# A change to a kernel

A Trainium2 kernel in raw Bass. Each change is traced through the code before it is run; then its result is given, and at the end why.

## The inputs

From the reference program:

~~~python
kernel_name = 'mk_early_fusion_d1_tok_img768_r4_c45caa'
~~~

The reference program's inputs, by name, type and shape:

~~~text
x: float32 [8, 3, 96, 96]
txt: float32 [8, 128, 192]
L0_tok_W_lin: float32 [192, 768]
L0_tok_b_lin: float32 [192]
L0_attn_w_qkv: float32 [576, 192]
L0_attn_b_qkv: float32 [576]
L0_attn_w_proj: float32 [192, 192]
L0_attn_b_proj: float32 [192]
L0_ffn_switch_w: float32 [192, 8]
L0_ffn_switch_b: float32 [8]
L0_ffn_w1: float32 [8, 192, 768]
L0_ffn_b1: float32 [8, 768]
L0_ffn_w2: float32 [8, 768, 192]
L0_ffn_b2: float32 [8, 192]
~~~

## The kernel

This version passes the check below. Parts that the changes do not touch are left out, as marked.

~~~python
import concourse.bass as bass
from concourse import mybir
from contextlib import ExitStack
B, CH, IMG, PATCH = 8, 3, 96, 16
D = 192
NIMG = (IMG // PATCH) ** 2
NTXT = 128
N = NIMG + NTXT
TOK = B * N
P = 128
T = -(-TOK // P)
LAST = TOK - (T - 1) * P
PD = CH * PATCH * PATCH
KC = PD // P
H, HD = 12, 16
HG, HQ = 3, 4
DC = D // 2
QKV = 3 * D
EXP, F = 8, 768
CAP = int(1.25 * TOK / EXP)
SLOTS = CAP + CAP % 2
SD = D + 2
NOBODY = 1e6
HALF = SLOTS // 2
FC = F // P
KR = N - P
EB = 3
ET = -(-B // EB)
EPS = 1.1920928955078125e-07
LNEPS = 1e-5
# ... lines 31 to 38 stand in the diff
    return P * t // N
def batches(t):
    return (P * t + rows(t) - 1) // N - first_batch(t) + 1
def pieces(b, lo, hi):
# ... lines 43 to 49 left out
C_ID, C_PAR, C_SEL, C_LOW, C_BSEL, C_EXP = 0, P, P + TOK, P + TOK + HG * N, 2 * P + TOK + HG * N, 2 * P + TOK + HG * N + 2 * T
C_TOK = C_EXP + T * EXP
C_END = C_TOK + T
def fusion_kernel(nc, x, wlin, blin, txt, wqkv, bqkv, bproj, sww, swb, w1, b1, w2, b2, consts, out):
    f32, bf16, i16, u16, u32 = (mybir.dt.float32, mybir.dt.bfloat16, mybir.dt.int16, mybir.dt.uint16,
# ... lines 55 to 57 left out
    AX = mybir.AxisListType
    ctx = ExitStack()
    with ctx:
        def sb(name, shape, dt=f32):
            return ctx.enter_context(nc.sbuf_tensor(name, shape, dt))[:]
# ... lines 63 to 67 left out
        slots = dram("slots", (EXP * SLOTS, SD), f32)
# ... lines 69 to 71 left out
        ident = cst[:, C_ID:C_ID + P]
# ... lines 73 to 77 left out
        ident_b = sb("ident_b", [P, P], bf16)
        sel_b = sb("sel_b", [P, HG * N], bf16)
        h = sb("h", [P, T, D])
        xT = sb("xT", [DC, 2, TOK])
        wprojT = sb("wprojT", [DC, 2, D], bf16)
        proj_scale = sb("proj_scale", [P, D])
        bproj_b = sb("bproj_b", [P, D])
        swb_b = sb("swb_b", [P, EXP])
# ... lines 86 to 92 stand in the diff
        std = sb("std", [P, T])
        rstd = sb("rstd", [P, T])
        ymax = sb("ymax", [P, T])
        ymin = sb("ymin", [P, T])
        rmax = sb("rmax", [P, T * H])
        gcol = sb("gcol", [P, 2])
        gred = sb("gred", [P, 2])
        sc = sb("sc", [P, 64])
        S = sb("S", [P, 2, H])
        lg = sb("lg", [P, 6, T, EXP])
        onehot = sb("onehot", [P, T, EXP], bf16)
        rt = sb("rt", [P, 8, T])
        slot = sb("slot", [P, T], u32)
        whose = sb("whose", [HALF, EXP, 2], u32)
        empty = sb("empty", [HALF, 16, SD])
        ones = sb("ones", [1, P])
        w1_a = sb("w1_a", [DC, HE, 2, F])
        w2_a = sb("w2_a", [P, HE, FC, D])
        def cutter(name, words):
            whole, at = sb(name, [P, words]), [0]
            def cut(n, dt=f32):
                if n is None:
                    at[0] = 0
                    return None
                assert at[0] + n <= words, (name, at, n)
                v = whole[:, at[0]:at[0] + n]
                at[0] += n
                return v if dt == f32 else v.bitcast(dt)
            return cut
        cut = cutter("attn", 3 * HG * TOK // 2 + 2 * B * D // 2 + T * P // 2)
# ... lines 123 to 129 left out
        G = cut(T * TOK // 2, bf16).rearrange("p (t n) -> p t n", n=TOK)
        cut(None)
        xeT = cut(2 * 2 * SLOTS).rearrange("p (k c n) -> p k c n", k=2, c=2)
        hT = cut(2 * FC * SLOTS).rearrange("p (k f n) -> p k f n", k=2, f=FC)
        oe = cut(2 * 2 * D).rearrange("p (k a d) -> p k a d", k=2, a=2)
        NB2 = EXP - HE
        cut = cutter("region", 18432)
        xn = cut(T * D).rearrange("p (t d) -> p t d", d=D)
        y = cut(T * QKV).rearrange("p (t c) -> p t c", c=QKV)
        yint = cut(T * QKV // 2, i16).rearrange("p (t c) -> p t c", c=QKV)
        emb_w = cut(KC * D).rearrange("p (c e) -> p c e", e=D)
        blin_b = cut(D)
        emb = cut(ET * D).rearrange("p (t e) -> p t e", e=D)
# ... lines 143 to 145 left out
        wqkvT = cut(2 * QKV).rearrange("p (c o) -> p c o", c=2)[0:DC]
        qk2 = y.rearrange("p t c -> p (t c)")[:, 0:T * 2 * D].bitcast(bf16).rearrange("p (t k c) -> p t k c", t=T, k=2 * HG)
        cut(None)
        bufs = {}
        for k in range(2):
            for n, words, dt in (("m", UW // 2, i16), ("q", UW // 2, i16), ("r", UW // 2, i16), ("pw", UW // 2, i16),
                                 ("x", UW // 2, u16), ("w", UW, f32), ("e", UW, f32)):
# ... lines 153 to 158 stand in the diff
        cut(None)
# ... lines 160 to 166 stand in the diff
        obuf_w = cut(T * D)
        obuf = obuf_w.rearrange("p (t d) -> p t d", d=D)
        cut(None)
        nm = cut(T * H)
# ... lines 171 to 175 left out
        cut = cutter("xf", T * SD)
        xs = cut(T * SD).rearrange("p (t d) -> p t d", d=SD)
        xf = xs[:, :, 0:D]
        cut(None)
        oint = cut(T * D // 2, i16).rearrange("p (t d) -> p t d", d=D)
# ... lines 181 to 183 left out
        wproj_n = sb("wproj_n", [DC, 2, D], bf16)
        ps = ctx.enter_context(nc.psum_tensor("ps", [P, 8 * 512], f32))
        def bank(k, n=1):
            return ps[:, 512 * k:512 * (k + n)]
        def bankb(k, n=1):
            return ps[:, 512 * k:512 * (k + n)].bitcast(bf16)
        def w1_of(e):
# ... lines 191 to 197 stand in the diff
                 "cmp_ok cnt_mm cnt_ok cntT_mm slot_ok xeT_mm xeT_ok h_mm h_ok oe_mm oe_ok out_ok dve_order act_order cst_b pool_made clamp_ok q_done pw_ok y2_sum o_first nb_free clamp_at half_b qx_done x_done pow_done tie_ok lt_ok le_ok whose_ok").split()
        s = {n: sem(n) for n in names}
        block = ctx.enter_context(nc.Block())
        text = [(b, pc) for b in range(B) for pc in pieces(b, NIMG, N)]
        image = [(b // EB, NIMG * (b % EB) + pc[2], pc) for b in range(B) for pc in pieces(b, 0, NIMG)]
# ... lines 203 to 205 left out
        def _(sp):
            def load(dst, src, what):
                sp.dma_start(dst, src).then_inc(s[what], 16)
            load(patches, x, "emb_in")
            load(emb_w, wlin, "emb_in")
            load(blin_b[0:1], blin.partition_broadcast(1), "emb_in")
            load(cst[:, :], consts, "cst_in")
            load(bqkv_b, bqkv.partition_broadcast(P), "bias_in")
            load(bproj_b[:, :], bproj.partition_broadcast(P), "bias_in")
            load(swb_b[:, :], swb.partition_broadcast(P), "bias_in")
            load(sww_s[:, :, :], sww, "bias_in")
# ... lines 217 to 232 stand in the diff
            sp.wait_ge(s["v_out"], 32)
            vb = v_dram.rearrange("(b n) c -> n b c", n=N)
            load(vmain.rearrange("p b u d -> p b (u d)"), vb[0:P], "v_in")
            sp.wait_ge(s["v_zero"], 2)
            for b in range(B):
                for g in range(HG):
                    load(vrest[KR * g:KR * (g + 1), b, :, HD * g:HD * (g + 1)],
                         vb[P:N, b, :].rearrange("n (j g d) -> n j g d", j=HQ, g=HG)[:, :, g, :], "v_in")
            sp.wait_ge(s["p_ok"], 2 * T)
            sp.wait_ge(s["inv_ok"], T)
# ... lines 243 to 254 stand in the diff
            pool.memset(ones, 1.0).then_inc(s["pool_zero"], 1)
            pool.memset(y[:, T - 1, :], 0.0).then_inc(s["pool_zero"], 1)
            pool.memset(lg, 0.0).then_inc(s["pool_zero"], 1)
            pool.memset(onehot, 0.0).then_inc(s["pool_zero"], 1)
            pool.memset(rmax, 0.0).then_inc(s["pool_zero"], 1)
            pool.memset(empty, 0.0).then_inc(s["pool_made"], 1)
            pool.wait_ge(s["pool_made"], 1)
            pool.memset(empty[:, :, D:D + 1], NOBODY).then_inc(s["pool_zero"], 1)
            pool.memset(vrest, 0.0).then_inc(s["v_zero"], 1)
# ... lines 264 to 274 stand in the diff
                pool.tensor_scalar(bufs["pw", k][:, 0:n], q, -128.0, 127.0 * 128.0, ALU.mult, ALU.add).then_inc(s["pw_ok"], 1)
            for t in range(T):
                R = rows(t)
                pool.wait_ge(s["y2_ok"], t + 1)
                pool.tensor_tensor(obuf[0:R, t, :], obuf[0:R, t, :], bproj_b[0:R, :], ALU.add).then_inc(s["y2_sum"], 1)
            pool.wait_ge(s["zeroed"], 16)
            pool.wait_ge(s["slot_ok"], 1)
            pool.wait_ge(s["xf_ok"], T + 2)
            for t in range(T):
                pool.indirect_dma_start(out=slots, out_offset=bass.IndirectOffsetOnAxis(ap=slot[0:rows(t), t:t + 1], axis=0),
                                        in_=xs[0:rows(t), t, :], in_offset=None, bounds_check=EXP * SLOTS - 1,
                                        oob_is_err=False).then_inc(s["scat"], 16)
            pool.wait_ge(s["stored"], 16 * T)
            pool.wait_ge(s["whose_ok"], 1)
            for e in range(EXP):
                pool.wait_ge(s["oe_ok"], 2 * (e + 1))
                for a in range(2):
                    pool.indirect_dma_start(out=out, out_offset=bass.IndirectOffsetOnAxis(ap=whose[0:HALF, e, a:a + 1], axis=0),
                                            in_=oe[0:HALF, e % 2, a, :], in_offset=None, bounds_check=TOK - 1, oob_is_err=False,
                                            compute_op=ALU.add).then_inc(s[("oe_out0", "oe_out1")[e % 2]], 16)
            pool.wait_ge(s["oe_out0"], 16 * EXP)
            pool.wait_ge(s["oe_out1"], 16 * EXP)
# ... lines 297 to 312 left out
        def _(pe):
            mm = nc.tensor.matmul
            tr = nc.tensor.transpose
            pe.wait_ge(s["emb_in"], 48)
            for j in range(ET):
                n = min(EB, B - EB * j) * NIMG
                if j == 0:
                    pe.wait_ge(s["pool_zero"], 2)
# ... lines 321 to 324 left out
                last.then_inc(s["emb_mm"], 1)
            pe.wait_ge(s["wdeq_ok"], 1)
            pe.wait_ge(s["cst_in"], 16)
# ... lines 328 to 331 left out
            last.then_inc(s["wT_mm"], 1)
            pe.wait_ge(s["wproj_ok"], 1)
# ... lines 334 to 341 left out
            last.then_inc(s["wT_mm"], 1)
            pe.wait_ge(s["wT_ok"], 3)
            def turn(t, src, ready, banks=(0, 1)):
# ... lines 345 to 348 left out
                last.then_inc(s["xnT_mm"], 1)
            def qkv(t):
                R = rows(t)
                pe.wait_ge(s["xT_ok"], t + 1)
                if t >= 3:
                    pe.wait_ge(s["y_ok"], t - 2)
# ... lines 355 to 358 left out
                last.then_inc(s["qkv_mm"], 1)
            for t in range(T + 1):
                if t < T:
                    if t >= 2:
                        pe.wait_ge(s["xT_ok"], t - 1)
# ... lines 364 to 366 left out
            def global_stat(n):
                pe.wait_ge(s["g_col"], n)
                for a in range(2):
                    last = tr(bank(7)[:, P * a:P * (a + 1)], gcol[:, a:a + 1].to_broadcast([P, P]), ident)
                last.then_inc(s["g_T"], 1)
            global_stat(1)
            for t in range(T):
                R = rows(t)
                pe.wait_ge(s["qkv_int"], 2 if t < TQ else 4)
                for k, name, ok in ((0, "qT_mm", "q_ok"), (1, "kT_mm", "k_ok")):
                    if t >= 2:
                        pe.wait_ge(s[ok], t - 1)
                    for g in range(HG):
                        last = tr(bankb(2 * k + t % 2)[:, P * g:P * g + R], qk2[0:R, t, HG * k + g, :], ident_b[0:R, 0:R])
                    last.then_inc(s[name], 1)
            for t in range(T):
                R = rows(t)
                pe.wait_ge(s["pair_ok"], 1 if t < TQ - 1 else 2)
# ... lines 385 to 398 left out
            def scores(t):
                if t >= 1:
                    pe.wait_ge(s["m_ok"], t)
# ... lines 402 to 424 left out
            def attend(t):
                b, nb_, R = first_batch(t), batches(t), rows(t)
                pe.wait_ge(s["pT_ok"], t + 1)
                if t == 0:
                    pe.wait_ge(s["v_in"], 16 * (1 + HG * B))
                if t >= 2:
                    pe.wait_ge(s["o_ok"], t - 1)
# ... lines 432 to 473 left out
            for t in range(T + 1):
                if t < T:
                    pe.wait_ge(s["xT_ok"], T + max(t - 3, 0))
                    turn(t, xf, ("xf_ok", t + 1), (0, 1, 3, 4))
                if t >= 1:
                    u, R = t - 1, rows(t - 1)
                    pe.wait_ge(s["xT_ok"], T + u + 1)
                    for c in range(2):
                        last = mm(bank(2)[0:R, EXP * u:EXP * (u + 1)], xT[:, c, P * u:P * u + R], sww_s[:, c, :],
                                  start=(c == 0), stop=(c == 1))
            last.then_inc(s["lg_mm"], 1)
            pe.wait_ge(s["p_col"], 1)
            for t in range(T):
                R = rows(t)
                last = tr(bank(3, 3)[:, P * t:P * t + R], rt[0:R, 2, t:t + 1].to_broadcast([R, P]), ident[0:R, 0:R])
            last.then_inc(s["prow_mm"], 1)
            for t in range(T):
# ... lines 491 to 508 stand in the diff
                    for a in range(2):
# ... lines 510 to 520 stand in the diff
                    for c in range(2):
                        last = mm(bank(2 + 3 * (e % 2) + f // 2)[:, SLOTS * (f % 2):SLOTS * (f % 2 + 1)],
                                  w1_of(e)[:, c, P * f:P * (f + 1)], xeT[0:DC, e % 2, c, :], start=(c == 0), stop=(c == 1))
                    if f % 2:
                        last.then_inc(s["h_mm"], 1)
# ... lines 526 to 543 stand in the diff
            A = nc.scalar.activation
            act.dma_start(wall, wqkv).then_inc(s["w_in"], 16)
            for j in range(ET):
# ... lines 547 to 556 stand in the diff
                  bank(3 + 2 * c, 2).rearrange("p (a o) -> p a o", a=2)[0:DC, :, 0:QKV // 2], ACT.Copy).then_inc(s["wT_ok"], 1)
# ... lines 558 to 572 stand in the diff
                lo = P * t
                for b in range(first_batch(t), first_batch(t) + batches(t)):
                    hi = min(N * (b + 1), P * t + rows(t))
                    last = A(kT[:, :, lo:hi],
                             bankb(2 + t % 2)[:, 0:HG * P].rearrange("p (g n) -> p g n", g=HG)[:, :, lo - P * t:hi - P * t],
# ... lines 578 to 583 stand in the diff
            def distance(t):
                act.wait_ge(s["s_mm"], t + 1)
                if t == 0:
                    act.wait_ge(s["v_out"], 32)
                if t >= 2:
                    act.wait_ge(s["r_ok"], t - 1)
                m = bufs["m", t % 2][:, 0:units(t) * N]
                if t < T - 1:
                    m = m.rearrange("p (a c) -> p a c", a=4)
                A(m, scores_view(t, 0), ACT.Relu, scale=sc[:, 20:21]).then_inc(s["m_ok"], 1)
            def square(t):
# ... lines 595 to 600 left out
                A(bufs["w", t % 2][:, 0:n], bufs["r", t % 2][:, 0:n], ACT.Square, bias=sc[:, 27:28]).then_inc(s["w_ok"], 1)
            def invert(t):
                act.wait_ge(s["e_ok"], t + 1)
                e = bufs["e", t % 2][:, 0:units(t) * N]
                A(e, e, ACT.Ln).then_inc(s["act_order"], 1)
                act.wait_ge(s["act_order"], t + 1)
                A(e, e, ACT.Exp, scale=-1.0).then_inc(s["inv_ok"], 1)
            def keep_probs(t):
# ... lines 609 to 613 left out
                A(probsT[0:HG * KR, H:H + k, :].rearrange("p u n -> p (u n)"),
                  bankb(4, 2)[0:HG * KR, P * H:P * (H + k)], ACT.Copy).then_inc(s["pT_ok"], 1)
            def first_of_out(t):
                R = rows(t)
                act.wait_ge(s["o_mm"], t + 1)
                A(obuf[0:R, t, :], bank(6 + t % 2)[0:R, 0:D], ACT.Copy, scale=batch_sel[0:R, t, 0:1]).then_inc(s["o_first"], 1)
# ... lines 620 to 631 left out
                    invert(i - 1)
            for t in range(T):
                R = rows(t)
# ... lines 635 to 650 stand in the diff
                        act.wait_ge(s["h_mm"], 3 * e + f // 2 + 1)
                        if e >= 2:
                            act.wait_ge(s["oe_mm"], e - 1)
                    last = A(hT[:, e % 2, f, :], bank(2 + 3 * (e % 2) + f // 2)[:, SLOTS * (f % 2):SLOTS * (f % 2 + 1)],
# ... lines 655 to 658 left out
        def _(dve):
            v = nc.vector
            made = {n: 0 for n in names}
            def done(ins, what="dve_order"):
                made[what] += 1
                ins.then_inc(s[what], 1)
                dve.wait_ge(s[what], made[what])
            dve.wait_ge(s["w_in"], 16)
# ... lines 667 to 676 left out
            for o in range(8):
                v.tensor_scalar(wdeq[:, o, :], wall[:, o, :], wst[:, o, 3:4], MAGIC, ALU.mult, ALU.add).then_inc(s["dve_order"], 1)
                made["dve_order"] += 1
            dve.wait_ge(s["dve_order"], made["dve_order"])
            for o in range(6):
                v.tensor_scalar(wdeq[:, o, :], wdeq[:, o, :], MAGIC, wst[:, o, 4:5], ALU.subtract, ALU.min).then_inc(s["dve_order"], 1)
# ... lines 683 to 685 left out
            last.then_inc(s["wproj_ok"], 1)
            dve.wait_ge(s["dve_order"], made["dve_order"])
            for o in range(6):
                last2 = v.tensor_scalar(wdeq[:, o, :], wdeq[:, o, :], wst[:, o, 2:3], None, ALU.mult)
            last2.then_inc(s["wdeq_ok"], 1)
# ... lines 691 to 718 stand in the diff
                                     bank(2 + 2 * (t % 3), 2).rearrange("p (a c) -> p a c", a=2)[0:R, :, 0:QKV // 2],
                                     bqkv_b[0:R].rearrange("p (a c) -> p a c", a=2), ALU.add), "y_ok")
# ... lines 721 to 728 stand in the diff
                dve.wait_ge(s["g_T"], made["g_T"])
                done(v.tensor_reduce(gred, bank(7)[:, 0:2 * P].rearrange("p (a n) -> p a n", a=2), AX.X, ALU.max))
                scale, ratio, top, inverse = (sc[:, at + k:at + k + 1] for k in range(4))
                done(v.tensor_scalar(gred, gred, 0.0, None, ALU.max))
                done(v.tensor_tensor(scale, gred[:, 0:1], gred[:, 1:2], ALU.add))
                done(v.tensor_scalar(scale, scale, 1.0 / 255.0 if kappa is None else kappa255, EPS, ALU.mult, ALU.max))
                if kappa is None:
                    done(v.reciprocal(ratio, scale))
                else:
                    done(v.reciprocal(inverse, scale))
                    done(v.tensor_scalar(ratio, inverse, kappa, None, ALU.mult))
                done(v.scalar_tensor_tensor(top, gred[:, 1:2], -1.0, ratio, ALU.mult, ALU.mult))
# ... lines 741 to 751 stand in the diff
                v.tensor_tensor(qT[:, :, P * t:P * t + R],
                                bankb(t % 2)[:, 0:HG * P].rearrange("p (g n) -> p g n", g=HG)[:, :, 0:R],
                                parity[:, P * t:P * t + R].unsqueeze(1).to_broadcast([P, HG, R]), ALU.mult).then_inc(s["q_ok"], 1)
                if t == TQ - 1 or t == T - 1:
                    b0, b1 = (0, PB) if t == TQ - 1 else (PB, B - 1)
                    dve.wait_ge(s["k_ok"], t + 1)
                    v.tensor_tensor(kpair[:, :, b0 * N:b1 * N], kT[:, :, b0 * N:b1 * N], kT[:, :, (b0 + 1) * N:(b1 + 1) * N],
                                    ALU.add).then_inc(s["pair_ok"], 1)
            sy = sc[:, 0:1]
# ... lines 761 to 763 left out
            for t in range(T):
# ... lines 765 to 769 left out
                v.tensor_reduce(ymin[:, t:t + 1], view, AX.XY if t < T - 1 else AX.X, ALU.min).then_inc(s["s0_read"], 1)
            dve.wait_ge(s["s0_read"], T)
            quantiser(4, rmax, ymin, sc[:, 8:9], sc[:, 9:10])
            dve.wait_ge(s["v_zero"], 2)
            done(v.tensor_scalar(nm, rmax, sc[:, 5:6], MAGIC, ALU.mult, ALU.add))
            v.tensor_scalar(sc[:, 20:21], sc[:, 5:6], -1.0, None, ALU.mult).then_inc(s["dve_order"], 1)
# ... lines 776 to 779 left out
            part = [nb_parts.rearrange("p t (j c) -> p t j c", j=HQ)[:, :, :, k:k + 7:3] for k in range(3)]
# ... lines 781 to 796 left out
            done(v.tensor_scalar(sc[:, 21:22], sc[:, 15:16], -1.0, None, ALU.mult))
            done(v.reciprocal(sc[:, 22:23], sc[:, 21:22]))
            done(v.tensor_scalar(sc[:, 23:24], sc[:, 22:23], 0.5, -0.5, ALU.mult, ALU.add))
            done(v.tensor_scalar(sc[:, 27:28], sc[:, 16:17], 0.5, None, ALU.mult), "half_b")
            done(v.tensor_scalar(sc[:, 28:29], sc[:, 27:28], sc[:, 27:28], -1.0, ALU.mult, ALU.mult))
            done(v.tensor_tensor(sc[:, 28:29], sc[:, 28:29], sc[:, 17:18], ALU.add))
            dve.wait_ge(s["nbT_mm"], 1)
# ... lines 804 to 810 stand in the diff
                                ALU.mult, ALU.add).then_inc(s["q_done"], 1)
            def times(t):
                k, n = t % 2, units(t) * N
# ... lines 814 to 816 left out
                v.tensor_scalar(bufs["r", k][:, 0:n], bufs["q", k][:, 0:n], sc[:, 21:22], None, ALU.mult).then_inc(s["qx_done"], 1)
            def rest(t):
# ... lines 819 to 821 left out
                v.tensor_tensor(r, r, bufs["m", k][:, 0:n], ALU.subtract).then_inc(s["r_ok"], 1)
# ... lines 823 to 835 left out
            def ratios(t):
                k, u = t % 2, units(t)
                dve.wait_ge(s["inv_ok"], t + 1)
                v.tensor_tensor(bufs["x", k][:, 0:u * N].rearrange("p (u n) -> p u n", n=N),
                                bufs["e", k][:, 0:u * N].rearrange("p (u n) -> p u n", n=N),
                                S[:, k, 0:u].unsqueeze(2).to_broadcast([P, u, N]), ALU.mult).then_inc(s["x_done"], 1)
# ... lines 842 to 855 left out
            def second_of_out(t):
                R = rows(t)
                dve.wait_ge(s["o_first"], t + 1)
                if batches(t) == 2:
                    v.scalar_tensor_tensor(obuf[0:R, t, :], bank(6 + t % 2)[0:R, D:2 * D], batch_sel[0:R, t, 1:2],
# ... lines 861 to 866 stand in the diff
                if i < T:
                    quotient(i)
                if e is not None:
# ... lines 870 to 878 left out
                if e is not None:
                    exps(e, range(8, 12))
                if x is not None:
# ... lines 882 to 891 stand in the diff
            for t in range(T):
# ... lines 893 to 904 stand in the diff
            def wide(col):
                return rt[:, col, :].unsqueeze(2).to_broadcast([P, T, EXP])
            for t0, t1, R in ((0, T - 1, P), (T - 1, T, LAST)):
                done(v.tensor_tensor(L[0][0:R, t0:t1], bank(2)[0:R, EXP * t0:EXP * t1].rearrange("p (t e) -> p t e", e=EXP),
                                     swb_b[0:R, :].unsqueeze(1).to_broadcast([R, t1 - t0, EXP]), ALU.add))
            done(v.tensor_reduce(rt[:, 0, :], L[0], AX.X, ALU.max))
# ... lines 911 to 920 left out
            v.tensor_copy(xs[:, :, D + 1], rt[:, 2, :]).then_inc(s["xf_ok"], 1)
# ... lines 922 to 926 left out
            def below(t):
                R, hi = rows(t), P * t + rows(t)
                v.tensor_scalar(G[0:R, t, 0:hi], prow[0:R, 0:hi], rt[0:R, 2, t:t + 1], None, ALU.is_lt).then_inc(s["lt_ok"], 1)
            def ties(t):
# ... lines 931 to 933 left out
                v.tensor_tensor(G[0:R, t, lo:hi], G[0:R, t, lo:hi], tie[0:R, lo:hi], ALU.add).then_inc(s["cmp_ok"], 1)
            for t in range(T):
                below(t)
                if t < T - 1:
                    v.tensor_scalar(G[:, t, P * (t + 1):], prow[:, P * (t + 1):], rt[:, 2, t:t + 1], None,
                                    ALU.is_le).then_inc(s["le_ok"], 1)
# ... lines 940 to 946 stand in the diff
            done(v.tensor_reduce(rt[:, 4, :], L[5], AX.X, ALU.add))
            done(v.tensor_scalar(rt[:, 5, :], rt[:, 4, :], float(CAP), 1e6, ALU.is_ge, ALU.mult))
            done(v.tensor_scalar(rt[:, 6, :], rt[:, 3, :], float(EXP), float(SLOTS), ALU.add, ALU.mult))
            done(v.tensor_tensor(rt[:, 5, :], rt[:, 5, :], rt[:, 4, :], ALU.add))
            done(v.tensor_tensor(slot[:, :], rt[:, 5, :], rt[:, 6, :], ALU.add), "slot_ok")
            done(v.tensor_scalar(rt[:, 7, :], rt[:, 4, :], float(CAP), None, ALU.is_ge))
            done(v.tensor_tensor(rt[:, 7, :], rt[:, 7, :], rt[:, 2, :], ALU.mult))
            for t in range(T):
# ... lines 955 to 979 stand in the diff
    p = np.arange(P)
    c[p, C_ID + p] = 1.0
    tok = np.arange(TOK)
    c[:, C_PAR:C_PAR + TOK] = ((p[:, None] // HD) % 2 == (tok[None, :] // N) % 2)
    for j in range(HQ):
# ... lines 985 to 1029 left out
~~~

## The check

Each version is built for the chip and then run in the instruction-level simulator with its race detector on. The run must end, and the outputs must be finite and agree with the reference within bounds. A version can fail by a data race, a semaphore race, a deadlock, NaN or inf, wrong values, a read of memory that it has not written, or a refusal by the build. The simulator fills memory that was never written with NaN and refuses most reads of bytes that still belong to an earlier tile. The race detector takes semaphore waits and drains, with what follows from them, as order. Queue order serves between TensorE's matmuls and transposes, except in the row-tile case below; on another engine it does not order a compute instruction's write after an earlier compute instruction's read, whatever the distance. It also counts as data races, when nothing orders them, two engines on one PSUM bank and 32-partition quadrant, reads included; two matmuls from different row tiles of one tiling mode into one bank and quadrant; and two Pool instructions in which different Q7 cores both read or both write the same 16 partitions, the cores being counted from each operand's start partition. A wait on an engine's compute instruction covers its earlier compute instructions. Most reads of SBUF or PSUM bytes last written under another tensor's name are refused, padding included.

## Change 1, to the kernel above

~~~diff
--- before.py
+++ after.py
@@ -31,8 +31,13 @@
 MAGIC = 1.5 * 2.0 ** 23
 PSCALE = 2.0 ** 111
 RSCALE = (4.0 / 3.0) * (1.0 - 2.0 ** -9 * (1.0 - 2.0 ** -9)) * 2.0 ** 112
+LNT = ((0, EB * N // P), (EB * N // P, 2 * EB * N // P), (2 * EB * N // P, T))
+assert ET == 3
 TQ = T // 2 + 1
 PB = P * TQ // N - 1
+YT = (0, 2, 4, 6, 8)
+Y2T = tuple(t + 1 for t in YT[1:])
+DC0 = 3
 def rows(t):
     return P if t < T - 1 else LAST
 def first_batch(t):
@@ -86,7 +91,6 @@
         sww_s = sb("sww_s", [DC, 2, EXP])
         probsT = sb("probsT", [P, 16, P], bf16)
         b1_s = sb("b1_s", [P, EXP, FC])
-        b2_s = sb("b2_s", [EXP, D])
         stat = sb("stat", [P, T, 6])
         mv = sb("mv", [P, T, 2])
         var = sb("var", [P, T])
@@ -153,6 +157,7 @@
                 bufs[n, k] = cut(words, dt)
         cut(None)
         w1_b = cut(NB2 * 2 * F).rearrange("p (e c f) -> p e c f", e=NB2, c=2)
+        b2_s = cut(EXP * D).rearrange("p (e d) -> p e d", e=EXP)
         w2_b = cut(NB2 * FC * D).rearrange("p (e c d) -> p e c d", e=NB2, c=FC)
         cut = cutter("share", EXP * 2 * SD)
         patches = cut(KC * B * NIMG).rearrange("p (c n) -> p c n", c=KC)
@@ -160,7 +165,6 @@
         oT = cut(TOK, bf16).rearrange("p (c n) -> p c n", c=2)[0:DC]
         cut(None)
         prow = cut(TOK)
-        cnt = cut(TOK)[0:EXP]
         cut(None)
         xe = cut(EXP * 2 * SD).rearrange("p (e a d) -> p e a d", e=EXP, a=2)
         cut = cutter("obuf", T * D)
@@ -191,7 +195,7 @@
             return w1_a[:, e] if e < HE else w1_b[0:DC, e - HE]
         def w2_of(e):
             return w2_a[:, e] if e < HE else w2_b[:, e - HE]
-        names = ("cst_in emb_in w_in bias_in txt_in h_in ffn_in ffn_in2 zeroed v_out v_in v_zero xe_in oe_out0 oe_out1 scat gath stored "
+        names = ("yint_ok v_int h_in0 h_in1 h_in2 xe_first oe_read cst_in emb_in w_in bias_in txt_in h_in ffn_in ffn_in2 zeroed v_out v_in v_zero xe_in oe_out0 oe_out1 scat gath stored "
                  "pool_zero emb_mm emb_sb var_ok std_ok xn_ok xnT_mm xT_ok wdeq_ok wproj_ok wT_mm wT_ok qkv_mm y_ok g_col g_T qkv_int "
                  "qT_mm kT_mm q_ok k_ok pair_ok s0_mm s0_read nb_ok nbT_mm nbT_ok s_mm m_ok r_ok w_ok e_ok inv_ok p_ok "
                  "pT_mm pT_ok o_mm o_ok obf_ok oT_mm oT_ok pr_mm y2_ok xf_ok lg_mm lg_ok ex_ok p_col prow_mm prow_ok "
@@ -217,16 +221,15 @@
             sp.wait_ge(s["pool_zero"], 1)
             for b, (t, r, n, k) in text:
                 load(h[r:r + k, t, :], txt[b, n - NIMG:n - NIMG + k, :], "txt_in")
-            for j, n, (t, r, m, k) in image[0::2]:
+            for j, n, (t, r, m, k) in image:
                 sp.wait_ge(s["emb_sb"], j + 1)
-                load(h[r:r + k, t, :], emb[n:n + k, j, :], "h_in")
+                load(h[r:r + k, t, :], emb[n:n + k, j, :], ("h_in0", "h_in1", "h_in2")[j])
             sp.wait_ge(s["pool_zero"], 7)
             load(slots.rearrange("(p a) d -> p a d", p=HALF), empty, "zeroed")
             load(w1_a[:, :, :, :], w1[:, 0:HE], "ffn_in")
             load(w2_a[:, :, :, :], w2[:, 0:HE], "ffn_in")
             load(b1_s[:, :, :], b1, "ffn_in")
-            load(b2_s[:, :], b2, "ffn_in")
-            sp.wait_ge(s["qkv_int"], 5)
+            sp.wait_ge(s["v_int"], 1)
             vint = yint.bitcast(bf16)
             load(v_dram[0:(T - 1) * P, :].rearrange("(t p) c -> p t c", p=P), vint[:, 0:T - 1, 2 * D:], "v_out")
             load(v_dram[(T - 1) * P:, :], vint[0:LAST, T - 1, 2 * D:], "v_out")
@@ -243,12 +246,14 @@
             sp.wait_ge(s["pT_mm"], T)
             load(w1_b[0:DC], w1[:, HE:], "ffn_in2")
             load(w2_b, w2[:, HE:], "ffn_in2")
+            load(b2_s, b2.partition_broadcast(P), "ffn_in2")
             for t in range(T):
                 sp.wait_ge(s["out_ok"], t + 1)
                 load(out[P * t:P * t + rows(t), :], h[0:rows(t), t, :], "stored")
             sp.wait_ge(s["scat"], 16 * T)
             for e in range(EXP):
-                load(xe[0:HALF, e], slots[e * SLOTS:(e + 1) * SLOTS, :].rearrange("(a p) d -> p a d", a=2), "xe_in")
+                load(xe[0:HALF, e], slots[e * SLOTS:(e + 1) * SLOTS, :].rearrange("(a p) d -> p a d", a=2),
+                     "xe_first" if e == 0 else "xe_in")
         @block.gpsimd
         def _(pool):
             pool.memset(h[:, T - 1, :], 0.0).then_inc(s["pool_zero"], 1)
@@ -264,11 +269,12 @@
             pool.memset(obuf_w, 0.0).then_inc(s["v_zero"], 1)
             for t in range(T):
                 k, n = t % 2, units(t) * N
-                pool.wait_ge(s["m_ok"], t + 1)
-                if t == 0:
+                m, q = bufs["m", k][:, 0:n], bufs["q", k][:, 0:n]
+                if t == DC0:
                     pool.wait_ge(s["clamp_at"], 1)
-                m, q = bufs["m", k][:, 0:n], bufs["q", k][:, 0:n]
-                pool.tensor_scalar(m, m, sc[:, 24:25], None, ALU.min).then_inc(s["clamp_ok"], 1)
+                if t >= DC0:
+                    pool.wait_ge(s["m_ok"], t + 1)
+                    pool.tensor_scalar(m, m, sc[:, 24:25], None, ALU.min).then_inc(s["clamp_ok"], 1)
                 pool.wait_ge(s["q_done"], t + 1)
                 if t >= 2:
                     pool.wait_ge(s["e_ok"], t - 1)
@@ -491,18 +497,13 @@
                 R = rows(t)
                 pe.wait_ge(s["cmp_ok"], t + 1)
                 pe.wait_ge(s["le_ok"], min(t + 1, T - 1))
-                for c in range(3):
-                    w = min(512, TOK - 512 * c)
-                    last = mm(bank(c)[0:EXP, 0:w], onehot[0:R, t, :], G[0:R, t, 512 * c:512 * c + w],
-                              start=(t == 0), stop=(t == T - 1))
+                for i in range(T):
+                    last = mm(bank(6)[0:rows(i), EXP * i:EXP * (i + 1)], G[0:R, t, P * i:P * i + rows(i)], onehot[0:R, t, :],
+                              start=(t == 0), stop=True, skip_group_check=(t > 0))
             last.then_inc(s["cnt_mm"], 1)
-            pe.wait_ge(s["cnt_ok"], 1)
-            for t in range(T):
-                R = rows(t)
-                last = tr(bank(6)[0:R, EXP * t:EXP * (t + 1)], cnt[:, P * t:P * t + R], ident[0:EXP, 0:EXP])
-            last.then_inc(s["cntT_mm"], 1)
-            def expert_in(e):
-                pe.wait_ge(s["xe_in"], 16 * EXP)
+            def expert_turn(e):
+                if e <= 1:
+                    pe.wait_ge(s["xe_first" if e == 0 else "xe_in"], 16 if e == 0 else 16 * (EXP - 1))
                 if e >= 1:
                     pe.wait_ge(s["xeT_ok"], e)
                 for c in range(2):
@@ -510,11 +511,12 @@
                         last = tr(bank(0)[0:DC, SLOTS * c + HALF * a:SLOTS * c + HALF * (a + 1)],
                                   xe[0:HALF, e, a, DC * c:DC * (c + 1)], ident[0:HALF, 0:HALF])
                 last.then_inc(s["xeT_mm"], 1)
+            def expert_in(e):
                 pe.wait_ge(s["xeT_ok"], e + 1)
                 if e == 0:
-                    pe.wait_ge(s["ffn_in"], 64)
+                    pe.wait_ge(s["ffn_in"], 48)
                 if e == HE:
-                    pe.wait_ge(s["ffn_in2"], 32)
+                    pe.wait_ge(s["ffn_in2"], 48)
                 for f in range(FC):
                     if e >= 2 and f % 2 == 0:
                         pe.wait_ge(s["h_ok"], 3 * (e - 2) + f // 2 + 1)
@@ -526,18 +528,21 @@
             def expert_out(e):
                 pe.wait_ge(s["h_ok"], 3 * (e + 1))
                 if e >= 1:
-                    pe.wait_ge(s["oe_ok"], 2 * e)
+                    pe.wait_ge(s["oe_read"], e)
                 for a in range(2):
                     o = bank(1)[0:HALF, D * a:D * (a + 1)]
-                    mm(o, ident[0:EXP, e:e + 1].to_broadcast([EXP, HALF]), b2_s[:, :], start=True, stop=False)
                     for f in range(FC):
                         last = mm(o, hT[:, e % 2, f, HALF * a:HALF * (a + 1)], w2_of(e)[:, f, :],
-                                  start=False, stop=(f == FC - 1))
+                                  start=(f == 0), stop=(f == FC - 1))
                 last.then_inc(s["oe_mm"], 1)
+            expert_turn(0)
             expert_in(0)
+            expert_turn(1)
             for e in range(EXP):
                 if e + 1 < EXP:
                     expert_in(e + 1)
+                if e + 2 < EXP:
+                    expert_turn(e + 2)
                 expert_out(e)
         @block.scalar
         def _(act):
@@ -547,10 +552,11 @@
                 n = min(EB, B - EB * j) * NIMG
                 act.wait_ge(s["emb_mm"], j + 1)
                 A(emb[0:n, j, :], bank(j)[0:n, 0:D], ACT.Copy).then_inc(s["emb_sb"], 1)
-                for jj, m, (t, r, _, k) in image[1::2]:
-                    if jj == j:
-                        act.wait_ge(s["emb_sb"], j + 1)
-                        act.dma_start(h[r:r + k, t, :], emb[m:m + k, j, :]).then_inc(s["h_in"], 16)
+            def deviation(c, n):
+                t0, t1 = LNT[c]
+                act.wait_ge(s["var_ok"], n + 1)
+                A(std[:, t0:t1], var[:, t0:t1], ACT.Sqrt).then_inc(s["std_ok"], 1)
+            deviation(0, 0)
             act.wait_ge(s["wT_mm"], 1)
             for c in range(2):
                 A(wqkvT[:, c, :].rearrange("p (a o) -> p a o", a=2),
@@ -558,15 +564,20 @@
             act.wait_ge(s["wT_mm"], 2)
             A(wprojT[:, :, :].rearrange("p c o -> p (c o)"), bankb(7)[0:DC, 0:2 * D], ACT.Copy).then_inc(s["wT_ok"], 1)
             A(proj_scale[:, :], bank(7)[:, 256:256 + D], ACT.Copy).then_inc(s["wT_ok"], 1)
-            act.wait_ge(s["var_ok"], 1)
-            A(std[:, :], var[:, :], ACT.Sqrt).then_inc(s["std_ok"], 1)
+            deviation(1, 1)
             def keep_turned(t, n, banks=(0, 1)):
                 R = rows(t)
                 act.wait_ge(s["xnT_mm"], n + 1)
                 A(xT[:, :, P * t:P * t + R], bank(banks[t % len(banks)])[0:DC, 0:2 * P].rearrange("p (c n) -> p c n", c=2)[:, :, 0:R],
                   ACT.Copy).then_inc(s["xT_ok"], 1)
             for t in range(T):
+                if t == 1:
+                    deviation(2, 2)
                 keep_turned(t, t)
+            for n, (t0, t1) in enumerate(((0, TQ), (TQ, T))):
+                act.wait_ge(s["yint_ok"], n + 1)
+                A(qk2.rearrange("p t k (j a d) -> p t (k j) a d", j=HQ, a=2)[:, t0:t1, :, 1, :],
+                  yint[:, t0:t1, 0:2 * D].rearrange("p t (x d) -> p t x d", d=HD), ACT.Copy).then_inc(s["qkv_int"], 1)
             act.wait_ge(s["cst_in"], 16)
             for t in range(T):
                 act.wait_ge(s["kT_mm"], t + 1)
@@ -578,6 +589,7 @@
                              ACT.Copy, scale=parity[:, N * b:N * b + 1])
                     lo = hi
                 last.then_inc(s["k_ok"], 1)
+            A(yint.bitcast(bf16)[:, :, 2 * D:], yint[:, :, 2 * D:], ACT.Copy).then_inc(s["v_int"], 1)
             act.wait_ge(s["nbT_mm"], 1)
             A(nbT, bankb(4, 2)[:, 0:T * P], ACT.Copy).then_inc(s["nbT_ok"], 1)
             act.preload_act_table_set("natural_log_exp_and_others")
@@ -635,16 +647,17 @@
                 act.wait_ge(s["oT_mm"], t + 1)
                 A(oT[:, :, P * t:P * t + R], bankb(t % 2)[0:DC, 0:2 * P].rearrange("p (c n) -> p c n", c=2)[:, :, 0:R],
                   ACT.Copy).then_inc(s["oT_ok"], 1)
-            act.wait_ge(s["var_ok"], 2)
-            A(std[:, :], var[:, :], ACT.Sqrt).then_inc(s["std_ok"], 1)
-            for t in range(T):
+            deviation(0, 3)
+            for t in range(T):
+                if t == 1:
+                    deviation(1, 4)
+                if t == LNT[1][0] + 1:
+                    deviation(2, 5)
                 keep_turned(t, T + t, (0, 1, 3, 4))
             act.wait_ge(s["lg_ok"], 1)
             A(lg[:, 3, :, :], lg[:, 2, :, :], ACT.Exp).then_inc(s["ex_ok"], 1)
             act.wait_ge(s["prow_mm"], 1)
             A(prow, bank(3, 3)[:, 0:TOK], ACT.Copy).then_inc(s["prow_ok"], 1)
-            act.wait_ge(s["cnt_mm"], 1)
-            A(cnt, bank(0, 3)[0:EXP, 0:TOK], ACT.Copy).then_inc(s["cnt_ok"], 1)
             for e in range(EXP):
                 for f in range(FC):
                     if f % 2 == 0:
@@ -691,28 +704,23 @@
             dve.wait_ge(s["cst_in"], 16)
             v.tensor_copy(ident_b[:, :], ident).then_inc(s["cst_b"], 1)
             v.tensor_copy(sel_b[:, :], cst[:, C_SEL:C_SEL + HG * N]).then_inc(s["cst_b"], 1)
-            def layer_norm(dst, ok):
-                for t in range(T):
+            def layer_norm(dst, ok, t0, t1):
+                for t in range(t0, t1):
                     v.bn_stats(stat[:, t, :], h[:, t, :]).then_inc(s["dve_order"], 1)
-                    made["dve_order"] += 1
+                made["dve_order"] += t1 - t0
                 dve.wait_ge(s["dve_order"], made["dve_order"])
-                for t in range(T):
+                for t in range(t0, t1):
                     v.bn_aggr(mv[:, t, :], stat[:, t, :]).then_inc(s["dve_order"], 1)
-                    made["dve_order"] += 1
+                made["dve_order"] += t1 - t0
                 dve.wait_ge(s["dve_order"], made["dve_order"])
-                v.tensor_scalar(var[:, :], mv[:, :, 1], LNEPS, None, ALU.add).then_inc(s["var_ok"], 1)
+                v.tensor_scalar(var[:, t0:t1], mv[:, t0:t1, 1], LNEPS, None, ALU.add).then_inc(s["var_ok"], 1)
                 made["std_ok"] += 1
                 dve.wait_ge(s["std_ok"], made["std_ok"])
-                done(v.reciprocal(rstd[:, :], std[:, :]))
-                for t in range(T):
+                done(v.reciprocal(rstd[:, t0:t1], std[:, t0:t1]))
+                for t in range(t0, t1):
                     v.tensor_scalar(dst[:, t, :], h[:, t, :], mv[:, t, 0:1], rstd[:, t:t + 1],
                                     ALU.subtract, ALU.mult).then_inc(s[ok], 1)
-            dve.wait_ge(s["txt_in"], 16 * len(text))
-            dve.wait_ge(s["h_in"], 16 * len(image))
-            layer_norm(xn, "xn_ok")
-            dve.wait_ge(s["bias_in"], 64)
-            dve.wait_ge(s["pool_zero"], 6)
-            for t in range(T):
+            def qkv_out(t):
                 R = rows(t)
                 dve.wait_ge(s["qkv_mm"], t + 1)
                 done(v.tensor_tensor(y[0:R, t, :].rearrange("p (a c) -> p a c", a=2),
@@ -721,8 +729,21 @@
                 v.tensor_reduce(ymax[:, t:t + 1], y[:, t, :], AX.X, ALU.max).then_inc(s["dve_order"], 1)
                 v.tensor_reduce(ymin[:, t:t + 1], y[:, t, :], AX.X, ALU.min).then_inc(s["dve_order"], 1)
                 made["dve_order"] += 2
+            dve.wait_ge(s["txt_in"], 16 * len(text))
+            dve.wait_ge(s["pool_zero"], 6)
+            dve.wait_ge(s["bias_in"], 64)
+            dve.wait_ge(s["h_in0"], 16 * sum(im[0] == 0 for im in image))
+            layer_norm(xn, "xn_ok", *LNT[0])
+            dve.wait_ge(s["h_in1"], 16 * sum(im[0] == 1 for im in image))
+            layer_norm(xn, "xn_ok", *LNT[1])
+            qkv_out(0)
+            dve.wait_ge(s["h_in2"], 16 * sum(im[0] == 2 for im in image))
+            layer_norm(xn, "xn_ok", *LNT[2])
+            for t in range(1, T):
+                qkv_out(t)
             dve.wait_ge(s["dve_order"], made["dve_order"])
             def quantiser(at, mx, mn, kappa=None, kappa255=None):
+                dve.wait_ge(s["dve_order"], made["dve_order"])
                 done(v.tensor_reduce(gcol[:, 0:1], mx, AX.X, ALU.max))
                 done(v.tensor_reduce(gcol[:, 1:2], mn, AX.X, ALU.min, negate=True), "g_col")
                 made["g_T"] += 1
@@ -741,11 +762,9 @@
                 done(v.tensor_scalar(top, top, MAGIC, 255.0 - MAGIC, ALU.add, ALU.add))
             quantiser(0, ymax, ymin)
             for t0, t1 in ((0, TQ), (TQ, T)):
-                done(v.tensor_scalar(yint[:, t0:t1, :], y[:, t0:t1, :], sc[:, 1:2], sc[:, 2:3], ALU.mult, ALU.min))
-                for a in range(2):
-                    v.tensor_copy(qk2.rearrange("p t k (j a d) -> p t (k j) a d", j=HQ, a=2)[:, t0:t1, :, a, :],
-                                  yint[:, t0:t1, 0:2 * D].rearrange("p t (x d) -> p t x d", d=HD)).then_inc(s["qkv_int"], 1)
-            v.tensor_copy(yint.bitcast(bf16)[:, :, 2 * D:], yint[:, :, 2 * D:]).then_inc(s["qkv_int"], 1)
+                done(v.tensor_scalar(yint[:, t0:t1, :], y[:, t0:t1, :], sc[:, 1:2], sc[:, 2:3], ALU.mult, ALU.min), "yint_ok")
+                v.tensor_copy(qk2.rearrange("p t k (j a d) -> p t (k j) a d", j=HQ, a=2)[:, t0:t1, :, 0, :],
+                              yint[:, t0:t1, 0:2 * D].rearrange("p t (x d) -> p t x d", d=HD)).then_inc(s["qkv_int"], 1)
             for t in range(T):
                 R = rows(t)
                 dve.wait_ge(s["qT_mm"], t + 1)
@@ -804,7 +823,12 @@
             done(v.memset(obuf[:, T - 1, :], 0.0), "nb_free")
             def quotient(t):
                 k, n = t % 2, units(t) * N
-                dve.wait_ge(s["clamp_ok"], t + 1)
+                if t < DC0:
+                    m = bufs["m", k][:, 0:n]
+                    dve.wait_ge(s["m_ok"], t + 1)
+                    done(v.tensor_scalar(m, m, sc[:, 24:25], None, ALU.min))
+                else:
+                    dve.wait_ge(s["clamp_ok"], t + 1 - DC0)
                 if t >= 4:
                     dve.wait_ge(s["pT_mm"], t - 3)
                 v.tensor_scalar(bufs["q", k][:, 0:n], bufs["m", k][:, 0:n], sc[:, 22:23], sc[:, 23:24],
@@ -861,6 +885,11 @@
                                            obuf[0:R, t, :], ALU.mult, ALU.add).then_inc(s["o_ok"], 1)
                 else:
                     v.engine_nop().then_inc(s["o_ok"], 1)
+            def range_of(part, col, ok, n):
+                dve.wait_ge(s[ok], n)
+                v.tensor_reduce(ymax[:, col:col + 1], part, AX.XY, ALU.max).then_inc(s["dve_order"], 1)
+                v.tensor_reduce(ymin[:, col:col + 1], part, AX.XY, ALU.min).then_inc(s["dve_order"], 1)
+                made["dve_order"] += 2
             for i in range(T + 5):
                 e = i - 1 if 1 <= i <= T else None
                 x = i - 2 if 2 <= i <= T + 1 else None
@@ -882,10 +911,13 @@
                     powers(x)
                 if i >= 5:
                     second_of_out(i - 5)
+                if i == T + 2:
+                    range_of(obuf[:, 0:T - 2, :], 0, "o_ok", T - 2)
+                if i == T + 4:
+                    range_of(obuf[:, T - 2:, :], 1, "o_ok", T)
                 if x is not None:
                     probs(x)
-            dve.wait_ge(s["o_ok"], T)
-            quantiser(36, obuf_w, obuf_w, sy, sc[:, 10:11])
+            quantiser(36, ymax[:, 0:2], ymin[:, 0:2], sy, sc[:, 10:11])
             done(v.tensor_scalar(oint, obuf, sc[:, 37:38], sc[:, 38:39], ALU.mult, ALU.min))
             done(v.tensor_copy(obf, oint), "obf_ok")
             done(v.tensor_scalar(proj_scale[:, :], proj_scale[:, :], sc[:, 36:37], None, ALU.mult))
@@ -893,12 +925,16 @@
                 R = rows(t)
                 dve.wait_ge(s["pr_mm"], t + 1)
                 v.tensor_tensor(obuf[0:R, t, :], bank(2 + t % 4)[0:R, 0:D], proj_scale[0:R, :], ALU.mult).then_inc(s["y2_ok"], 1)
-            dve.wait_ge(s["y2_sum"], T)
-            quantiser(44, obuf_w, obuf_w)
+                if t in Y2T:
+                    n = Y2T.index(t)
+                    range_of(obuf[:, YT[n]:YT[n + 1], :], n, "y2_sum", YT[n + 1])
+            range_of(obuf[:, YT[-1]:, :], len(Y2T), "y2_sum", T)
+            quantiser(44, ymax[:, 0:len(YT)], ymin[:, 0:len(YT)])
             dve.wait_ge(s["oT_mm"], T)
             done(v.tensor_scalar(oint, obuf, sc[:, 45:46], sc[:, 46:47], ALU.mult, ALU.min))
-            done(v.scalar_tensor_tensor(h[:, :, :], oint, sc[:, 44:45], h[:, :, :], ALU.mult, ALU.add))
-            layer_norm(xf, "xf_ok")
+            for t0, t1 in LNT:
+                done(v.scalar_tensor_tensor(h[:, t0:t1, :], oint[:, t0:t1, :], sc[:, 44:45], h[:, t0:t1, :], ALU.mult, ALU.add))
+                layer_norm(xf, "xf_ok", t0, t1)
             v.tensor_copy(xs[:, :, D], token_no).then_inc(s["xf_ok"], 1)
             dve.wait_ge(s["lg_mm"], 1)
             L = [lg[:, k, :, :] for k in range(6)]
@@ -940,7 +976,7 @@
                 if t >= 1:
                     ties(t - 1)
             ties(T - 1)
-            dve.wait_ge(s["cntT_mm"], 1)
+            dve.wait_ge(s["cnt_mm"], 1)
             for t0, t1, R in ((0, T - 1, P), (T - 1, T, LAST)):
                 done(v.tensor_tensor(L[5][0:R, t0:t1], bank(6)[0:R, EXP * t0:EXP * t1].rearrange("p (t e) -> p t e", e=EXP),
                                      onehot[0:R, t0:t1, :], ALU.mult))
@@ -955,25 +991,28 @@
                 R = rows(t)
                 v.scalar_tensor_tensor(h[0:R, t, :], xf[0:R, t, :], rt[0:R, 7, t:t + 1], h[0:R, t, :],
                                        ALU.mult, ALU.add).then_inc(s["out_ok"], 1)
-            for e in range(EXP + 1):
-                if e < EXP:
-                    if e == 0:
-                        dve.wait_ge(s["xe_in"], 16 * EXP)
-                        v.tensor_copy(whose, xe[0:HALF, :, :, D]).then_inc(s["whose_ok"], 1)
-                    dve.wait_ge(s["xeT_mm"], e + 1)
-                    if e >= 2:
-                        dve.wait_ge(s["h_mm"], 3 * (e - 1))
-                    v.tensor_copy(xeT[0:DC, e % 2], bank(0)[0:DC, 0:2 * SLOTS].rearrange("p (c n) -> p c n", c=2)
-                                  ).then_inc(s["xeT_ok"], 1)
-                if e >= 1:
-                    u = e - 1
-                    dve.wait_ge(s["oe_mm"], u + 1)
-                    if u >= 2:
-                        dve.wait_ge(s[("oe_out0", "oe_out1")[u % 2]], 32 * (u // 2))
-                    for a in range(2):
-                        last = v.tensor_scalar(oe[0:HALF, u % 2, a, :], bank(1)[0:HALF, D * a:D * (a + 1)],
-                                               xe[0:HALF, u, a, D + 1:D + 2], None, ALU.mult)
-                        last.then_inc(s["oe_ok"], 1)
+            def keep_expert(e):
+                dve.wait_ge(s["xeT_mm"], e + 1)
+                if e >= 2:
+                    dve.wait_ge(s["h_mm"], 3 * (e - 1))
+                v.tensor_copy(xeT[0:DC, e % 2], bank(0)[0:DC, 0:2 * SLOTS].rearrange("p (c n) -> p c n", c=2)
+                              ).then_inc(s["xeT_ok"], 1)
+            keep_expert(0)
+            dve.wait_ge(s["xe_in"], 16 * (EXP - 1))
+            v.tensor_copy(whose, xe[0:HALF, :, :, D]).then_inc(s["whose_ok"], 1)
+            keep_expert(1)
+            dve.wait_ge(s["ffn_in2"], 48)
+            for e in range(EXP):
+                if e + 2 < EXP:
+                    keep_expert(e + 2)
+                dve.wait_ge(s["oe_mm"], e + 1)
+                if e >= 2:
+                    dve.wait_ge(s[("oe_out0", "oe_out1")[e % 2]], 32 * (e // 2))
+                o = oe[0:HALF, e % 2]
+                done(v.tensor_tensor(o, bank(1)[0:HALF, 0:2 * D].rearrange("p (a d) -> p a d", a=2),
+                                     b2_s[0:HALF, e, :].unsqueeze(1).to_broadcast([HALF, 2, D]), ALU.add), "oe_read")
+                for a in range(2):
+                    v.tensor_scalar(o[:, a, :], o[:, a, :], xe[0:HALF, e, a, D + 1:D + 2], None, ALU.mult).then_inc(s["oe_ok"], 1)
 def constants():
     import numpy as np
     c = np.zeros((P, C_END), np.float32)
~~~

### Trace

1. Hunks in order.
- Constants: LNT, YT, Y2T and DC0 are new. N=164, TOK=1312, T=11, LAST=32, so LNT=(0,3),(3,7),(7,11), TQ=6, SLOTS=206, HALF=103.
- Buffers: b2_s moves into "region" as [P,8,192]; cnt is gone.
- SP: all image loads go through SP on h_in0/1/2. The V store waits on v_int. b2 is loaded on ffn_in2, and xe splits into xe_first and xe_in.
- Pool: it clamps only from t=3.
- PE: counts accumulate directly in bank 6. The transposes of xe become expert_turn, and the bias matmul is dropped.
- ACT: three sqrt pieces per norm, half of the qk2 copies, and the V copy; the cnt copy is dropped.
- DVE: layer norm in pieces, qkv_out, yint_ok, the first three clamps, range_of, and the expert bias.

2. Does a layer norm piece read image rows that have not landed? Group j=0 holds batches 0 to 2, tokens 0 to 491; tiles 0 to 2 end at token 383. Group 1 ends at 983, and tile 6 ends at 895. Each h_inJ is awaited at its full total, and txt_in and pool_zero 6 come first. Closed by `h_in0 ... 16 * sum(im[0] == 0 ...)` and its two fellows.

3. Can the split sqrt deadlock? ACT runs deviation 0 and 1, then keep_turned(0), then deviation 2. DVE runs LN0, LN1, qkv_out(0), LN2. qkv_out(0) needs qkv_mm 1, which needs xT_ok 1 from keep_turned(0), and ACT issues that before deviation(2,2). The turns involved need only the early xn_ok values out of the seven already given. In the second norm, keep_turned(0) needs only piece 0 before deviation(1,4), and keep_turned(3), a piece 1 tile, comes before deviation(2,5). No cycle. The indices 0 to 5 match the six var_ok increments.

4. The qk2 copies. DVE now issues, for each half:
`done(v.tensor_scalar(yint[:, t0:t1, :], ...), "yint_ok")`, then the a=0 copy with `.then_inc(s["qkv_int"], 1)`.
ACT, for each half: `act.wait_ge(s["yint_ok"], n + 1)`, then the a=1 copy with `.then_inc(s["qkv_int"], 1)`.
Is the overlay of qk2 on y safe? One tile of qk2 takes 384 words and one of y takes 576. Half 0 of qk2 is words 0 to 2303, which are y tiles 0 to 3, already read when yint_ok is 1. DVE meanwhile reads y tiles 6 to 10, from word 3456. Half 1 is words 2304 to 4223, written after yint_ok 2, when all reads of y are over. No overlap hazard there.

5. Does the wait on qkv_int name the right increments? PE: `pe.wait_ge(s["qkv_int"], 2 if t < TQ else 4)`. There are four increments: DVE half 0, ACT half 0, DVE half 1, ACT half 1. The value 2 is meant as DVE half 0 plus ACT half 0.
After its half 0 copy, DVE goes straight on to the second tensor_scalar, waits only on its own yint_ok increment, and issues the half 1 copy. It never waits for ACT. ACT half 0 needs only yint_ok 1, and nothing makes it finish before DVE half 1. So the value 2 can also come from DVE half 0 plus DVE half 1 while ACT's a=1 copy is still writing.
PE would then transpose `qk2[0:R, t, HG * k + g, :]` for t=0 and 1, whose odd 16-wide pieces come from ACT. The wait is met by different sets of increments, and the data under it is not ordered on that path. The architecture page of the Trainium skill has each engine run its own stream, with order only through semaphores. Before the change all these increments came from DVE, in order, with ACT absent.

6. Does some other PE wait cover ACT half 0 before the first transpose? The printed lines between are `global_stat(1)`, which waits on g_col, given by DVE before yint exists. The other waits in that loop are q_ok and k_ok for t>=2, after transposes 0 and 1 have already read qk2. Nothing closes it. The value 4 is the full total and is sound.

7. V copy: ACT runs it after yint_ok 2 and its kT work; SP waits v_int 1. One producer, one increment. Closed.

8. Clamps: DVE clamps t=0,1,2 after m_ok t+1 and waits on itself through done. Pool clamps from t=3, and DVE waits clamp_ok t+1-3, so 1 at t=3 and 8 at t=10, with eight Pool increments. Closed.

9. range_of: YT=(0,2,4,6,8), Y2T=(3,5,7,9). At t=3, n=0, tiles 0 and 1 wait y2_sum 2. The last call waits 11 on tiles 8 to 10. The quantiser now waits dve_order before it reads ymax. For the attention output, o_ok 9 covers tiles 0 to 8 and 11 the rest. Closed.

10. Count matmuls: at t=0 every i=0..10 has `start=(t == 0)` in bank 6, at columns 8i. The PSUM page of the Trainium skill states that first_mm clears the bits of the whole 2 KiB bank in the written quadrants, not only those of its own columns. So the start at i=1 clears the bits of i=0, and so on. After t=0, bits remain only for i=10 in quadrant 0 and i=9 in quadrants 1 to 3. At t=1, with start False, the other column groups overwrite, and the counts from token tile 0 are lost. Ranks for most tokens come out too low, and the slots collide. `skip_group_check=(t>0)` does not alter the bits. This is a second fault, of wrong values, and it is certain.

11. Expert phase: PE runs turn0, in0, turn1, then in1, turn2, out0. DVE runs keep0, keep1, keep2, then waits oe_mm 1. keep2 needs h_mm 3, given by in0. out(1) waits oe_read 1, which follows the bias add. No cycle. xe_in totals 16*7, xe_first 16, ffn_in 48 and ffn_in2 48, matching 7, 1, 3 and 3 loads. Bank 1 uses 384 of 512 columns. Closed.

12. b2_s adds 1536 words inside the 18432 of region. HE stands in a line left out, so that total cannot be formed. The load follows pT_mm T, and DVE waits ffn_in2 48 before reading.

13. Weighing: two faults stand. The qkv_int wait comes first, early in attention. Two engines increment it, and the partial value 2 does not say which increments arrived. A detector that asks whether a wait can be met by different increments meets this on every schedule. Because the shared count is itself ambiguous, a semaphore race is the likelier report than a plain data race. The lost counts in bank 6 come much later and would give wrong values if the first were not caught. The forecast is a semaphore race on qkv_int.

Verdict before the run: it fails with a semaphore race (chance of passing: 4 in 100).

### Result

The version failed with a semaphore race.

~~~text
SemaphoreRace: DVE (I-2505) increments semaphore 141:qkv_int from 2 to 3 and is not ordered after PE (I-505)'s wait for it >= 2, which can be met by Activation (I-1964) (incremented it to 2) and also by this update: on hardware the wait may pass after either.
~~~

## Trying a fix

Step 5 found it: DVE (I-2505) raises qkv_int from 2 to 3, while PE (I-505) waits for 2, meant to include Activation (I-1964). Each producer needs its own count. Step 10's lost counts in bank 6 would surface next, so one start must serve that bank.

~~~diff
--- before.py
+++ after.py
@@ -196,5 +196,5 @@
         def w2_of(e):
             return w2_a[:, e] if e < HE else w2_b[:, e - HE]
-        names = ("yint_ok v_int h_in0 h_in1 h_in2 xe_first oe_read cst_in emb_in w_in bias_in txt_in h_in ffn_in ffn_in2 zeroed v_out v_in v_zero xe_in oe_out0 oe_out1 scat gath stored "
+        names = ("qk_odd yint_ok v_int h_in0 h_in1 h_in2 xe_first oe_read cst_in emb_in w_in bias_in txt_in h_in ffn_in ffn_in2 zeroed v_out v_in v_zero xe_in oe_out0 oe_out1 scat gath stored "
                  "pool_zero emb_mm emb_sb var_ok std_ok xn_ok xnT_mm xT_ok wdeq_ok wproj_ok wT_mm wT_ok qkv_mm y_ok g_col g_T qkv_int "
                  "qT_mm kT_mm q_ok k_ok pair_ok s0_mm s0_read nb_ok nbT_mm nbT_ok s_mm m_ok r_ok w_ok e_ok inv_ok p_ok "
@@ -379,5 +379,6 @@
             for t in range(T):
                 R = rows(t)
-                pe.wait_ge(s["qkv_int"], 2 if t < TQ else 4)
+                pe.wait_ge(s["qkv_int"], 1 if t < TQ else 2)
+                pe.wait_ge(s["qk_odd"], 1 if t < TQ else 2)
                 for k, name, ok in ((0, "qT_mm", "q_ok"), (1, "kT_mm", "k_ok")):
                     if t >= 2:
@@ -500,5 +501,5 @@
                 for i in range(T):
                     last = mm(bank(6)[0:rows(i), EXP * i:EXP * (i + 1)], G[0:R, t, P * i:P * i + rows(i)], onehot[0:R, t, :],
-                              start=(t == 0), stop=True, skip_group_check=(t > 0))
+                              start=(t == 0 and i == 0), stop=True, skip_group_check=(t > 0 or i > 0))
             last.then_inc(s["cnt_mm"], 1)
             def expert_turn(e):
@@ -578,5 +579,5 @@
                 act.wait_ge(s["yint_ok"], n + 1)
                 A(qk2.rearrange("p t k (j a d) -> p t (k j) a d", j=HQ, a=2)[:, t0:t1, :, 1, :],
-                  yint[:, t0:t1, 0:2 * D].rearrange("p t (x d) -> p t x d", d=HD), ACT.Copy).then_inc(s["qkv_int"], 1)
+                  yint[:, t0:t1, 0:2 * D].rearrange("p t (x d) -> p t x d", d=HD), ACT.Copy).then_inc(s["qk_odd"], 1)
             act.wait_ge(s["cst_in"], 16)
             for t in range(T):
~~~

DVE alone now raises `qkv_int` and Activation alone raises `qk_odd`; each reaches 2, and PE waits for both halves' writers. In bank 6 the start at t=0, i=0 spans 128 partitions, so it clears all four quadrants; the other columns overwrite once and then add. The flag is passed wherever start is false, as the change already does. Left-out uses of `qkv_int`, the semaphore total and the region size remain risks, but a pass is likelier. Chance of passing: 77 in 100.

The patched version failed with a data race.

~~~text
RaceCondition: Single-core race (core 0)
READ(xf) without proper synchronization with prior op WRITE(xf) which is DVE instruction #463, but this READ is only synchronized with DVE instructions through #461.
Prior Instruction I-3102 : DVE TensorScalarPtr out=[dt.float32@xf_set+194:[[2134, 128], [1, 192]]] in=[dt.float32@h_set+192:[[2112, 128], [1, 192]], dt.float32@mv_set+2:[[22, 128], [1, 1]], dt.float32@rstd_set+1:[[11, 128], [1, 1]]] op0=AluOpType.subtract reverse0=False op1=AluOpType.mult reverse1=False apply_transpose=False is_tensor_scalar_addr=False is_scalar_tensor_tensor=False is_tensor_tensor_scan=False negate_second_output=False  update:S[xf_ok]++1
[cut]
~~~

### A second try, on top of the first

The semaphore race is gone, and a fault it hid now shows. The cut message names the write of xf tile 1, DVE #463, and a read ordered only through #461. `oint` lies in the same buffer from word 0, 96 words a tile, while `xs` takes 194. `layer_norm(xf, "xf_ok", t0, t1)` for tiles 0 to 2 writes words up to 579. The next pass of the `for t0, t1 in LNT:` loop reads oint tiles 3 to 6, words 288 to 671. It overlaps tile 1 (194 to 385) and tile 2, but not tile 0, #462, which fits #461 being the reciprocal. Values would be lost too, so a wait cannot help. The change moved the h update into that loop. Every read of oint must finish before the first xf write; moving oint could exceed the buffer if left-out cuts follow, so the update goes first.

~~~diff
--- before.py
+++ after.py
@@ -934,6 +934,6 @@
             dve.wait_ge(s["oT_mm"], T)
             done(v.tensor_scalar(oint, obuf, sc[:, 45:46], sc[:, 46:47], ALU.mult, ALU.min))
+            done(v.scalar_tensor_tensor(h[:, :, :], oint, sc[:, 44:45], h[:, :, :], ALU.mult, ALU.add))
             for t0, t1 in LNT:
-                done(v.scalar_tensor_tensor(h[:, t0:t1, :], oint[:, t0:t1, :], sc[:, 44:45], h[:, t0:t1, :], ALU.mult, ALU.add))
                 layer_norm(xf, "xf_ok", t0, t1)
             v.tensor_copy(xs[:, :, D], token_no).then_inc(s["xf_ok"], 1)
~~~

The single update reads all of `oint` and waits for itself through `done` before any piece of the norm writes `xf`, as the kernel did before the change. The pieces, the `var_ok` and `std_ok` counts and the order on Activation stay as they are. No new deadlock arises. What remains unproven lies later: the bank 6 counts with one start, and the expert phase, whose counts were traced closed. Either may hide a further fault, but a pass is likelier. Chance of passing: 80 in 100.

The patched version passed the check.

The passing run confirms that the last patch cures the race, without a chip run. It gives up only the piecewise `h` update. The cut message does not name the reading instruction; that moving only this update was enough points to its read of `oint`. Bank 6's edit was not tested alone. "would surface next" was false: `oint` did; "one start must serve that bank" also: i outermost, each group finished over t, works. "Each producer needs its own count" is too strong: a wait for all four increments, or DVE's second copy ordered after Activation's first, would serve. "Every read of oint must finish before the first xf write" is too strong: pieces taken last to first, with the `xf_ok` waits and Activation's order changed to match, or separate storage for `oint`, would serve.

## Why change 1 failed

The rule for `qkv_int` comes from the message: the increments that a partial count stands for must be the ones that reach it first. An increment that the wait did not count is safe when ordered after the wait, or after the increments counted; DVE's second copy was ordered after neither. Before the change every increment came from DVE's single stream, two copies per half, so the count named the copies.

The second fault has its own rule: bytes shared by two views may be written under the new name only after the old name's last read of them. Before the change, one update read the whole of `oint` before `layer_norm` wrote any of `xf`.

A chip would be exposed to the first fault too (not run): the architecture page of the Trainium skill says the engines run in parallel and synchronise only through semaphores. With DVE's two increments alone, PE could transpose `qk2` while ACT still writes its `a=1` pieces.

The trace in hindsight. Step 5 decided the first fault; step 6, which excluded another covering wait, also holds.

Step 10's `start=(t == 0)` in bank 6 recounts correctly, but no run reached it unpatched. The patched version has one start there, at t=0 and i=0, and passed with it, which does not show what the old line would have done.

The trace missed the overlay of `oint` and `xf`. Step 3 followed the pieces of the second norm for deadlock only, not for the bytes that they share; the second run found that fault. So "two faults stand" in step 13 counts one too few.

Step 12's space total rested on left-out lines. The kernel built with `b2_s` in place, so the region held it.

To carry over. When part of one engine's work moves to another but keeps its semaphore, check each partial count for every mix of increments that reaches it. When a whole-buffer step is cut into pieces, recheck buffers that overlay each other.
